# A change to a kernel

A Trainium2 kernel in raw Bass. Each change is traced through the code before it is run; then its result is given, and at the end why.

## The inputs

The reference program's inputs, by name, type and shape:

~~~text
L0_attn_x: float32 [4, 1024, 128]
L0_attn_Wq: float32 [128, 128]
L0_attn_bq: float32 [128]
L0_attn_Wk: float32 [128, 128]
L0_attn_bk: float32 [128]
L0_attn_Wv: float32 [64, 128]
L0_attn_bv: float32 [64]
L0_attn_Wqv: float32 [512, 128]
L0_attn_bqv: float32 [512]
L0_attn_Ws: float32 [1, 40]
L0_attn_bs: float32 [1]
L0_attn_Wf: float32 [128, 128]
L0_attn_bf: float32 [128]
L0_attn_Wr1: float32 [256, 128]
L0_attn_br1: float32 [256]
L0_attn_Wr2: float32 [128, 256]
L0_attn_br2: float32 [128]
L0_attn_g1: float32 [128]
L0_attn_b1: float32 [128]
L0_attn_g2: float32 [128]
L0_attn_b2: float32 [128]
L0_ffn_W1: float32 [512, 128]
L0_ffn_b1: float32 [512]
L0_ffn_W2: float32 [128, 512]
L0_ffn_b2: float32 [128]
~~~

## The kernel

This version passes the check below. Parts that the changes do not touch are left out, as marked.

~~~python
import numpy as np
import concourse.bass as bass
from concourse import mybir
# ... lines 4 to 9 stand in the diff
ds = bass.ds
BATCH, SEQ, DIM = 4, 1024, 128
HEADS, HD, R, QK = 16, 8, 8, 32
HIDDEN, FF = 2 * DIM, 4 * DIM
P = 128
TB = SEQ // P
TILES = BATCH * TB
U = BATCH * HEADS
SLOTS = 4
GROUPS = U // SLOTS
GPB = HEADS // SLOTS
# ... lines 21 to 30 stand in the diff
PAIRS_ALONG = TILES // PAIR - PAIRS_BEFORE
BLOCK_TILES = HALF // P
BLOCKS = TILES // BLOCK_TILES
EPS = 1e-5
LOADS = 1 + PARTS
STORES = 1 + PARTS
DMA = 16
# ... lines 38 to 43 left out
class Resident:
    def __init__(self, nc, ctx):
        def sb(name, shape, dtype=FP32):
            return ctx.enter_context(nc.sbuf_tensor(name, shape, dtype))
# ... lines 48 to 57 left out
        self.minus_half = sb("minus_half", [P, PAIR * PAIRS_BEFORE])
        self.qs_bias = sb("qs_bias", [P, HEADS])
# ... lines 60 to 80 stand in the diff
class Projections:
    def __init__(self, nc, ctx, res, name, ring, turned, qk, v):
        def sb(what, shape, dtype=FP32):
            return [ctx.enter_context(nc.sbuf_tensor(f"{name}_{what}{r}", shape, dtype)) for r in range(ring)]
        self.banks = len(turned)
        def sem(what):
            return ctx.enter_context(nc.semaphore(f"{name}_{what}"))
        self.nc, self.res, self.ring = nc, res, ring
# ... lines 89 to 91 left out
        self.rstd = sb("rstd", [P, 2, PAIR])
        self.shift = sb("shift", [P, 2, PAIR])
# ... lines 94 to 100 stand in the diff
                                                                     sem("z_turned"), sem("xnT_ready"))
# ... lines 102 to 108 stand in the diff
        return n % self.ring if isinstance(n, int) else 0
    def bank_at(self, n):
        return n % self.banks if isinstance(n, int) else 0
    def wait_left(self, engine, done, n, each=1, of=None):
        of = of or self.ring
        if not isinstance(n, int) or n >= of:
            engine.wait_ge(done, each * (n - of + 1))
# ... lines 116 to 135 left out
    def normalize(self, act, n, tile, which):
        res, a = self.res, self.at(n)
# ... lines 138 to 140 left out
        for c in range(PAIR):
            src = (res.x, res.y)[which][:, ds(tile + c, 1), :].rearrange("p t d -> p (t d)")
            dst = (res.y[:, ds(tile + c, 1), :].rearrange("p t d -> p (t d)") if which == 0
                   else self.z[a][:, c, :])
            last = self.nc.scalar.activation(dst, src, ACT.Identity, bias=self.shift[a][:, which, c:c + 1],
                                             scale=self.rstd[a][:, which, c:c + 1])
        last.then_inc((self.y_ready, self.z_ready)[which], 1)
    def take_values(self, dve, n, tile):
        dve.wait_ge(self.v_done, n + 1)
        tiles = self.v_bank[self.bank_at(n)][:, 0:PAIR_COLS].rearrange("p (c w) -> p c w", w=P)
        self.nc.vector.tensor_tensor(self.res.v[:, ds(tile, PAIR), :], tiles[:, :, 0:VW],
# ... lines 152 to 163 stand in the diff
        m, rstd, shift = self.moment[a], self.rstd[a][:, which, :], self.shift[a][:, which, :]
        pool.tensor_tensor(rstd, m[:, which, :, 1], self.res.minus_half[:, 0:PAIR], ALU.pow).then_inc(
            self.power_ready, 1)
        pool.wait_ge(self.power_ready, done)
        pool.tensor_tensor(shift, m[:, which, :, 0], rstd, ALU.mult).then_inc(self.rstd_ready, 1)
    def add_biases(self, pool, n, tile):
        res = self.res
        pool.wait_ge(self.z_ready, n + 1).then_inc(self.stood, 1)
        for all_, row in ((res.y, R_BF), (res.x, R_BR2)):
            t = all_[:, ds(tile, PAIR), :]
            pool.tensor_tensor(t, t, again(res.rows[:, row:row + DIM], PAIR), ALU.add).then_inc(self.biased, 1)
# ... lines 175 to 181 left out
    def qk(self, pe, n):
        pe.wait_ge(self.xnT_ready, n + 1)
        self.wait_left(pe, self.full_ready, n, 2, of=self.banks)
# ... lines 185 to 190 left out
    def values(self, pe, n):
        if self.v_bank is self.qk_bank or self.v_bank[0] is self.qk_bank[0]:
            pe.wait_ge(self.full_ready, 2 * n + 2)
        self.wait_left(pe, self.v_ready, n, of=self.banks)
        for c in range(PAIR):
            for e in COLUMN_TILES:
                last = self.nc.tensor.matmul(self.v_bank[self.bank_at(n)][e, c * P:(c + 1) * P],
                                             self.xnT[self.at(n)][:, c * P + e.start:c * P + e.stop],
                                             self.res.proj[:, :], start=True, stop=True)
        last.then_inc(self.v_done, 1)
    def take_turned(self, act, n):
        act.wait_ge(self.z_turned, n + 1)
        self.wait_left(act, self.v_done, n)
        self.nc.scalar.activation(self.xnT[self.at(n)][:, :], self.turned_bank[self.bank_at(n)][:, 0:PAIR_COLS],
                                  ACT.Identity, bias=self.res.colsT[:, C_B1:C_B1 + 1],
# ... lines 206 to 226 stand in the diff
            queue.dma_start(self.res.q_parts[:, heads, :, cols].rearrange("c h d s -> (h d) c s"),
                            parts[:, :, 0, :]).then_inc(stored, DMA)
        for c in k:
            queue.dma_start(self.res.k_parts[heads, c, :, cols], parts[:, c, 1, :]).then_inc(stored, DMA)
class Mixing:
    def __init__(self, nc, ctx, res):
        def sb(name, shape, dtype=FP32):
            return ctx.enter_context(nc.sbuf_tensor(name, shape, dtype))
        def sem(name):
            return ctx.enter_context(nc.semaphore(name))
        self.nc, self.res = nc, res
# ... lines 238 to 255 left out
    def step(self, dve, G, b, g, what, first=0, end=TB):
        part = slice(first * SLOTS, end * SLOTS)
        flat = lambda x: x[:, :, :].rearrange("p e s -> p (e s)")
        if what == "denominators":
# ... lines 260 to 263 left out
            self.nc.vector.reciprocal(flat(self.rden), flat(self.den)).then_inc(self.rden_ready, 1)
        elif what == "logit sums":
            dve.wait_ge(self.logit_product, G + 1)
            self.nc.vector.tensor_reduce(self.work[:, part, :], self.product[:, part, :, :], AX.X,
                                         ALU.add).then_inc(self.logit_sum, end - first)
# ... lines 269 to 273 left out
        elif what == "query part":
            dve.wait_ge(self.logit_scaled, G + 1)
            self.nc.vector.tensor_tensor(
# ... lines 277 to 279 left out
                .to_broadcast([P, TB, SLOTS, R]), ALU.add).then_inc(self.logit_ready, 1)
# ... lines 281 to 283 left out
        elif what == "shift":
            dve.wait_ge(self.top_ready, G + 1)
            self.nc.vector.tensor_tensor(self.work, self.work, spread(self.top[:, :], R),
                                    ALU.subtract).then_inc(self.logit_shifted, 1)
# ... lines 288 to 326 left out
class FeedForwardWeights:
    def __init__(self, nc, ctx, res):
        def sb(name, shape, dtype=FP32):
            return ctx.enter_context(nc.sbuf_tensor(name, shape, dtype))
        def sem(name):
            return ctx.enter_context(nc.semaphore(name))
        self.nc, self.res = nc, res
# ... lines 334 to 344 left out
    def load(self, sp, a):
        for dst, src in ((self.w1_n[:, :, :], a["W1"].rearrange("(k p) d -> p k d", p=P)),
# ... lines 347 to 349 left out
            sp.dma_start(dst, src).then_inc(self.loaded, DMA)
    def turn_ternary(self, pe, bank):
        pe.wait_ge(self.loaded, DMA * 4)
# ... lines 353 to 358 left out
    def take_ternary(self, act, bank):
        act.wait_ge(self.turned, 1)
        for n, w in enumerate((self.w1T, self.w2T)):
            self.nc.scalar.activation(w[:, :], bank[n][:, :], ACT.Copy).then_inc(self.copied, 1)
# ... lines 363 to 370 left out
    def take_relu(self, act, bank):
        act.wait_ge(self.turned, 2)
        for n, w in enumerate((self.wr1T, self.wr2T)):
            self.nc.scalar.activation(w[:, :], bank[0][:, n * HIDDEN:(n + 1) * HIDDEN],
                                      ACT.Copy).then_inc(self.copied, 1)
# ... lines 376 to 393 left out
    def ternary(self, dve, n):
        w, above, below = (self.w1T, self.w2T)[n][:, :], self.above[:, :], self.below[:, :]
        v, done = self.nc.vector, self.tern_step
        dve.wait_ge(self.scale_ready, 3)
        if n > 0:
            dve.wait_ge(done, 5 * n)
        v.tensor_scalar(above, w, self.scale[:, n, 0:1], None, ALU.is_gt).then_inc(done, 1)
        v.tensor_scalar(below, w, self.scale[:, n, 1:2], None, ALU.is_lt).then_inc(done, 1)
        dve.wait_ge(done, 5 * n + 2)
        v.tensor_tensor(above, above, below, ALU.subtract).then_inc(done, 1)
        dve.wait_ge(done, 5 * n + 3)
        v.tensor_tensor(above, above, w, ALU.subtract).then_inc(done, 1)
        dve.wait_ge(done, 5 * n + 4)
        v.tensor_tensor(w, w, above, ALU.add).then_inc(done, 1)
# ... lines 408 to 413 left out
def turn_tiles(nc, bank, src, identity, done):
    for c in range(BLOCK_TILES):
        last = nc.tensor.transpose(bank[:, c * P:(c + 1) * P], src[:, c, :], identity[:, :])
    last.then_inc(done, 1)
class BlockNorm:
    def __init__(self, nc, ctx, res, name, src):
        def sb(what, shape):
            return ctx.enter_context(nc.sbuf_tensor(f"{name}_{what}", shape, FP32))
        def sem(what):
            return ctx.enter_context(nc.semaphore(f"{name}_{what}"))
        self.nc, self.res, self.src = nc, res, src
# ... lines 425 to 458 left out
class AttentionOutput:
    def __init__(self, nc, ctx, res, mix):
        def sem(name):
            return ctx.enter_context(nc.semaphore(name))
        self.nc, self.res, self.mix = nc, res, mix
# ... lines 464 to 468 left out
    def copy(self, act, j):
        if not isinstance(j, int) or j > 0:
            act.wait_ge(self.turned, j).then_inc(self.stood, 1)
        if not isinstance(j, int):
            act.wait_ge(self.mix.att_done, GROUPS + (j + SEQ // HALF) // BLOCKS).then_inc(self.stood, 1)
        self.nc.scalar.activation(self.att[:, :, :], block_tiles(self.res.att, j), ACT.Copy).then_inc(self.copied, 1)
# ... lines 475 to 477 left out
    def take(self, act, j, bank):
        act.wait_ge(self.turned, j + 1)
        self.nc.scalar.activation(self.attT[:, :], bank[:, :], ACT.Copy).then_inc(self.attT_ready, 1)
# ... lines 481 to 492 left out
def prepare(nc, res, a):
    ctx = ExitStack()
    with ctx:
        def sb(name, shape, dtype=FP32):
            return ctx.enter_context(nc.sbuf_tensor(name, shape, dtype))
        def sem(name):
            return ctx.enter_context(nc.semaphore(name))
# ... lines 500 to 507 left out
        bank = [ctx.enter_context(nc.psum_tensor(f"prep{n}", [P, HALF], FP32)) for n in range(8)]
        project = Projections(nc, ctx, res, "first", PAIRS_BEFORE, turned=bank[0:2], qk=bank[2:4], v=bank[4:6])
        tiles_before = PAIR * PAIRS_BEFORE
# ... lines 511 to 515 left out
        w_turned, cols_turned, w_copied, cols_ready = (sem("w_turned"), sem("cols_turned"), sem("w_copied"),
                                                       sem("cols_ready"))
        ws_summed, selb_ready, qsb_summed, proj_ready = (sem("ws_summed"), sem("selb_ready"), sem("qsb_summed"),
# ... lines 519 to 524 stand in the diff
        cuts = [0, TB // 2, tiles_before, TILES]
        weights = [(wq_n[:, :], a["Wq"]), (wk_n[:, :], a["Wk"]), (wv_n[:, :], a["Wv"]),
                   (wqv_n[:, :, :], a["Wqv"].rearrange("(k p) d -> p k d", p=P))]
        for at, name, n in ((C_BQ, "bq", 1), (C_BK, "bk", 1), (C_G1, "g1", 1), (C_B1, "b1", 1),
                            (C_G2, "g2", 1), (C_B2, "b2", 1), (C_BR1, "br1", HIDDEN // P),
                            (C_FB1, "fb1", FF // P), (C_BQV, "bqv", QK * HEADS // P)):
            weights.append((cols_n[at:at + n, :], a[name].rearrange("(n p) -> n p", p=P)))
# ... lines 532 to 534 left out
        for at, name, n in ((R_BV, "bv", VW), (R_BS, "bs", 1), (R_BF, "bf", DIM), (R_BR2, "br2", DIM),
                            (R_FB2, "fb2", DIM)):
# ... lines 537 to 539 left out
        def _(sp):
            x_tiles = a["x"].rearrange("b (t p) d -> p (b t) d", p=P)
            def load_x(n):
                piece = slice(cuts[n], cuts[n + 1])
                sp.dma_start(res.x[:, piece, :], x_tiles[:, piece, :]).then_inc(x_in[n], DMA)
            load_x(0)
            load_x(1)
            for dst, src in weights[0::2]:
                sp.dma_start(dst, src).then_inc(weights_in, DMA)
# ... lines 549 to 563 stand in the diff
            pool.memset(res.identf[:, :], 0.0).then_inc(cleared, 1)
            pool.memset(res.identb[:, :], 0.0).then_inc(cleared, 1)
# ... lines 566 to 576 left out
            for dst, src in rows:
                pool.dma_start(dst, src).then_inc(rows_in, DMA)
            for n in range(4):
                a_, b_ = cuts[n % 2], cuts[n % 2 + 1]
                pool.wait_ge(var_ready, n + 1)
                pool.tensor_tensor(rstd[:, a_:b_], moment[:, a_:b_, 1], res.minus_half[:, 0:b_ - a_],
# ... lines 583 to 592 stand in the diff
            for dst, src in weights[1::2]:
                act.dma_start(dst, src).then_inc(weights_in, DMA)
            act.wait_ge(cols_turned, 1)
            nc.scalar.activation(res.colsT[:, :], bank[7][:, 0:N_COLS], ACT.Copy).then_inc(cols_ready, 1)
            nc.scalar.activation(res.bq_scaled[:, :], bank[7][:, C_BQ:C_BQ + 1], ACT.Copy,
                                 scale=HD ** -0.5).then_inc(cols_ready, 1)
            act.wait_ge(w_turned, 1)
            nc.scalar.activation(res.qkvT[:, 0:2 * DIM], bank[6][:, 0:2 * DIM], ACT.Copy).then_inc(w_copied, 1)
# ... lines 601 to 615 stand in the diff
        @block.tensor
        def _(pe):
            pe.wait_ge(ident_ready, 4)
            pe.wait_ge(weights_in, DMA * len(weights))
# ... lines 620 to 623 left out
            nc.tensor.transpose(bank[6][:, 3 * DIM:3 * DIM + VW], wv_n[:, :],
                                res.identf[0:VW, 0:VW]).then_inc(w_turned, 1)
# ... lines 626 to 639 left out
            for n in range(2, PAIRS_BEFORE):
                if n + 1 < PAIRS_BEFORE:
# ... lines 642 to 646 left out
            project.values(pe, PAIRS_BEFORE - 2)
            project.values(pe, PAIRS_BEFORE - 1)
            pe.wait_ge(wf_in, DMA)
            nc.tensor.transpose(bank[6][:, 2 * DIM:3 * DIM], wf_n[:, :], res.identf[:, :]).then_inc(wf_turned, 1)
        @block.vector
        def _(dve):
            dve.memset(ones[:, :], 1.0)
            dve.memset(res.proj[:, VW + HEADS:P], 0.0).then_inc(proj_ready, 1)
            def moments(n, which):
                src, done = (res.x, res.y)[which], 2 * which + n + 1
                if which == 0:
                    dve.wait_ge(x_in[n], DMA)
# ... lines 659 to 663 left out
                dve.wait_ge(stats_done, done)
# ... lines 665 to 667 left out
                dve.wait_ge(moments_done, done)
                part = moment[:, cuts[n]:cuts[n + 1], 1]
                nc.vector.tensor_scalar(part, part, EPS, None, ALU.add).then_inc(var_ready, 1)
            def normalize(n, which):
                dve.wait_ge(rstd_ready, 2 * which + n + 1)
                for t in range(cuts[n], cuts[n + 1]):
                    dst = res.y[:, t, :] if which == 0 else project.z[t // PAIR][:, t % PAIR, :]
# ... lines 675 to 686 left out
            dve.wait_ge(weights_in, DMA * len(weights))
# ... lines 688 to 691 left out
            dve.wait_ge(sel_ready, 1)
            for k in range(QK * HEADS // P):
# ... lines 694 to 702 stand in the diff
            dve.wait_ge(qsb_summed, 1)
            dve.wait_ge(rows_in, DMA * len(rows))
            nc.vector.tensor_scalar(res.qs_bias[:, :], bank[7][:, 128:128 + HEADS], QK ** -0.5,
# ... lines 706 to 714 stand in the diff
    ctx = ExitStack()
    with ctx:
        def sb(name, shape, dtype=FP32):
            return ctx.enter_context(nc.sbuf_tensor(name, shape, dtype))
        def pb(name, shape):
# ... lines 720 to 726 stand in the diff
        rowmax = sb("rowmax", [P, 2, TB, 2])
# ... lines 728 to 734 stand in the diff
        col_bank = [pb(f"col_bank{n}", [P, HALF]) for n in range(2)]
        row_bank = [pb(f"row_bank{n}", [P, HALF]) for n in range(2)]
        out_bank = pb("out_bank", [P, HALF])
        logit_bank = pb("logit_bank", [P, HALF])
# ... lines 739 to 744 stand in the diff
        exp_done, max_done, pv_done = sem("exp_done"), sem("max_done"), sem("pv_done")
        high_ready, pieces_ready, max_split = sem("high_ready"), sem("pieces_ready"), sem("max_split")
# ... lines 747 to 752 left out
        mix.work = logit_bank[:, 0:logits].rearrange("p (m r) -> p m r", r=R)
        mix.total_work = logit_bank[:, logits:logits + TB * SLOTS]
        halves = lambda t: t.rearrange("p (c h i) -> p c h i", c=TB // 2, h=2)
        block = ctx.enter_context(nc.Block())
        @block.sync
# ... lines 758 to 764 stand in the diff
                    u = G * SLOTS + s
                    if s == 1 and not first and not last:
                        sp.wait_ge(project.stored, STORES * DMA * (G if along else PAIRS_ALONG))
                        sp.wait_ge(project.v_ready, G if along else PAIRS_ALONG)
                    if not (last and s >= 1):
                        if not (first and s == 0):
# ... lines 771 to 784 left out
            with sp.Fori(PAIRS_ALONG, GROUPS - 1) as G:
                group(G, False, False, False)
# ... lines 787 to 817 stand in the diff
                    last = nc.tensor.matmul(out_bank[ih * VW:(ih + 1) * VW, :], v_op[slot][:, t, :],
                                            halves(prob[:, t, :])[:, :, ih, :], start=(t == 0), stop=(t == TB - 1))
                last.then_inc(pv_done, 1)
            def denominators(u, slot):
                for k in range(2):
                    pe.wait_ge(quad_in[k], DMA * (u + 1))
# ... lines 824 to 842 left out
            def group(G, first, last, along):
                for s in range(SLOTS):
                    u = G * SLOTS + s
                    before = not (first and s == 0)
                    ahead = not (last and s >= 2)
                    Gv, sv, sp_ = (G if s < 2 else G + 1), (s + 2) % SLOTS, (s - 1) % SLOTS
# ... lines 849 to 859 stand in the diff
                            if t == 1 and before:
                                pe.wait_ge(outT_ready, u)
                            values(u, s, t - 1)
                        elif before:
                            values(u - 1, sp_, TB - 1)
                        if t == 2 and not (last and s == SLOTS - 1):
                            if s == 1 and not first:
                                pe.wait_ge(mix.den_ready, G)
                            elif s == 3 and along:
# ... lines 869 to 872 left out
                        if t == 6 and before:
# ... lines 874 to 878 left out
                            elif along and s == 2:
                                pe.wait_ge(project.full_ready, 2 * G + 2)
# ... lines 881 to 889 left out
                        if last and (s, t) == (2, 0):
                            pe.wait_ge(max_done, 2 * TB * U)
# ... lines 892 to 896 left out
                        if last and (s, t) == (3, 3):
                            pe.wait_ge(ffw.scale_ready, 1)
                            joined.turn(pe, 0, row_bank[1])
                        if last and (s, t) == (3, 5):
                            pe.wait_ge(ffw.copied, 4)
                            joined.project(pe, 0, row_bank[0])
                        if along and (s, t) == (2, 4):
                            pe.wait_ge(max_rows_ready, u + 2)
                            project.qk(pe, G)
                        if along and (s, t) == (3, 0):
                            pe.wait_ge(mix_in_ready, u - 1)
# ... lines 908 to 922 stand in the diff
            with pe.Fori(PAIRS_ALONG, GROUPS - 1) as G:
                group(G, False, False, False)
            group(GROUPS - 1, False, True, False)
            values(U - 1, SLOTS - 1, TB - 1)
            pe.wait_ge(mix_in_ready, U - 1)
            turn_out(U - 1)
            denominators(U - 1, SLOTS - 1)
            pe.wait_ge(mix_in_ready, U)
            turn_den(GROUPS - 1)
        @block.scalar
        def _(act):
            def take_out(u, known_free=False):
# ... lines 935 to 937 left out
                nc.scalar.activation(outT[:, :], out_bank[:, :], ACT.Copy).then_inc(outT_ready, 1)
            def take_turned(u, G, slot):
                act.wait_ge(out_turned, u + 1)
                nc.scalar.activation(mix_in[:, ds(G % 2, 1), :, slot, :].rearrange("p g e w -> p (g e) w"),
                                     turn_bank[:, :].rearrange("p (e w) -> p e w", w=VW),
                                     ACT.Copy).then_inc(mix_in_ready, 1)
            def take_den(G):
                act.wait_ge(den_done, SLOTS * G + SLOTS)
                nc.scalar.activation(denT[:, :], den_bank[:, :], ACT.Copy).then_inc(denT_ready, 1)
            def take_rows(w, parity, slot_before, G_before):
                act.wait_ge(max_turned, w + 1)
                if slot_before is not None:
                    act.wait_ge(max_in[slot_before], DMA * (G_before + 1))
                nc.scalar.activation(max_rows[parity][:, :], turn_bank[0:MAX_PARTS * TB, 0:P],
                                     ACT.Copy).then_inc(max_rows_ready, 1)
            def group(G, first, last, along):
                for s in range(SLOTS):
                    u = G * SLOTS + s
                    before = not (first and s == 0)
                    for t in range(TB):
                        for h in range(2):
# ... lines 959 to 961 left out
                            act.wait_ge(col_scored, 2 * TB * u + 2 * t + h + 1)
                            nc.scalar.activation(prob[:, t, h * HALF:(h + 1) * HALF], col_bank[h][:, :],
                                                 ACT.Exp).then_inc(exp_done, 1)
# ... lines 965 to 983 left out
                        if last and (s, t) == (2, 1):
                            ffw.take_ternary(act, row_bank)
                        if last and (s, t) == (2, 6):
                            ffw.take_relu(act, row_bank)
                        if last and (s, t) == (3, 2):
                            joined.copy(act, 0)
                        if last and (s, t) == (3, 4):
                            joined.take(act, 0, row_bank[1])
# ... lines 992 to 1001 stand in the diff
                group(G, False, False, True)
# ... lines 1003 to 1005 left out
            take_out(U - 1)
            take_turned(U - 1, GROUPS - 1, SLOTS - 1)
            take_den(GROUPS - 1)
        @block.vector
        def _(dve):
            def row_max(v, parity, t, h):
                dve.wait_ge(row_scored, 2 * TB * v + 2 * t + h + 1)
                nc.vector.tensor_reduce(rowmax[:, parity, t, h:h + 1], row_bank[h][:, :], AX.X,
                                        ALU.max).then_inc(max_done, 1)
            def split_max(w, parity, step):
                reduce = nc.vector.tensor_reduce
                high, low = max_part(parity, 0), max_part(parity, 1)
                if step == 0:
                    dve.wait_ge(max_done, 2 * TB * w + 2 * TB)
                    reduce(high, rowmax[:, parity, :, :], AX.X, ALU.max)
                    reduce(pieces[:, :, 0], rowmax[:, parity, :, :], AX.X, ALU.max).then_inc(high_ready, 1)
                elif step == 1:
                    dve.wait_ge(high_ready, w + 1)
                    reduce(pieces[:, :, 1], high.unsqueeze(2), AX.X, ALU.max, negate=True).then_inc(pieces_ready, 1)
                else:
                    dve.wait_ge(pieces_ready, w + 1)
                    with nc.allow_low_precision(reason="the low part of a maximum is stored in bfloat16"):
                        reduce(low, pieces[:, :, :], AX.X, ALU.add).then_inc(max_split, 1)
# ... lines 1029 to 1048 left out
            def group(G, first, last, along):
                for s in range(SLOTS):
                    u = G * SLOTS + s
                    before = not (first and s == 0)
                    ahead = not (last and s >= 2)
                    for t in range(TB):
# ... lines 1055 to 1068 left out
                        if last and (s, t) == (3, 7):
                            joined.add(dve, 0, row_bank[0])
                        if along:
                            tile = (G + PAIRS_BEFORE) * PAIR
                            if (s, t) == (0, 2):
                                project.stats(dve, G, tile, 0)
                            elif (s, t) == (0, 3):
                                project.moments(dve, G, 0)
# ... lines 1077 to 1089 stand in the diff
            for v in range(2):
# ... lines 1091 to 1105 left out
        def _(pool):
            def pairs(u, slot, k, known_free):
                pool.wait_ge(exp_done, 2 * TB * u + 4 * k + 4)
                if not known_free:
                    if k % 2 == 0:
                        pool.wait_ge(den_done, u - 1)
                    else:
                        pool.wait_ge(quad_in[k // 2], DMA * u)
                dst = quad[:, slot % 2, k // 2, :] if k % 2 == 0 else addend[:, k // 2, :]
                pool.tensor_tensor(dst, prob[:, 2 * k, :], prob[:, 2 * k + 1, :], ALU.add).then_inc(pair_done, 1)
            def quads(u, slot, k):
                pool.wait_ge(pair_done, TB // 2 * u + 2 * k + 2).then_inc(mix.stood, 1)
                pool.dma_start(quad[:, slot % 2, k, :], addend[:, k, :], accum_op=ALU.add).then_inc(quad_in[k], DMA)
            def group(G, first, along):
                for s in range(SLOTS):
# ... lines 1121 to 1123 left out
                    for k in range(TB // 2):
                        if s == 2 and k == 3 and not first:
                            mix.mix(pool, G - 1)
                        pairs(u, s, k, first and (s == 0 or (s == 1 and k % 2 == 0)))
                        if k % 2 == 1:
                            quads(u, s, k // 2)
                        if along and s == 0 and k == 1:
                            project.rstd_of(pool, G, 0)
                        if along and s == 0 and k == 2:
# ... lines 1133 to 1140 stand in the diff
            group(0, True, True)
            with pool.Fori(1, PAIRS_ALONG) as G:
# ... lines 1143 to 1146 left out
def feed_forward(nc, res, mix, joined, ffw, out):
    ctx = ExitStack()
    with ctx:
        def sb(name, shape, dtype=FP32):
            return ctx.enter_context(nc.sbuf_tensor(name, shape, dtype))
        def sem(name):
            return ctx.enter_context(nc.semaphore(name))
# ... lines 1154 to 1156 left out
        G = GROUPS - 1
# ... lines 1158 to 1176 left out
        def steps(engine, step, extra=None):
# ... lines 1178 to 1186 left out
        def _(sp):
            rows = out.rearrange("b (t p) d -> (b t) p d", p=P)
            def step(k):
                if live(k - 3):
                    sp.wait_ge(y_ready, k - 2)
                    sp.dma_start(rows[ds((k - 3) * T, T)].rearrange("t p d -> p t d"),
                                 y_out[:, :, :]).then_inc(y_stored, DMA)
            steps(sp, step)
            sp.wait_ge(y_stored, DMA * N)
# ... lines 1196 to 1269 left out
        def _(act):
# ... lines 1271 to 1280 left out
            def step(k):
# ... lines 1282 to 1294 left out
                if live(k - 2):
                    act.wait_ge(norm3.turned, k - 1)
                    nc.scalar.activation(x3nT[:, :], turn_bank[:, :], ACT.Copy).then_inc(x3nT_ready, 1)
# ... lines 1298 to 1345 left out
        res = Resident(nc, ctx)
# ... lines 1347 to 1374 left out
~~~

## The check

Each version is built for the chip and then run in the instruction-level simulator with its race detector on. The run must end, and the outputs must be finite and agree with the reference within bounds. A version can fail by a data race, a semaphore race, a deadlock, NaN or inf, wrong values, a read of memory that it has not written, or a refusal by the build. The simulator fills memory that was never written with NaN and refuses most reads of bytes that still belong to an earlier tile.

## Change 1, to the kernel above

~~~diff
--- before.py
+++ after.py
@@ -4,6 +4,8 @@
 from contextlib import ExitStack
 FP32 = mybir.dt.float32
 BF16 = mybir.dt.bfloat16
+FP32R = mybir.dt.float32r
+I32 = mybir.dt.int32
 ALU = mybir.AluOpType
 ACT = mybir.ActivationFunctionType
 AX = mybir.AxisListType
@@ -21,10 +23,13 @@
 VW = R * HD
 COLUMN_TILES = (slice(0, P // 2), slice(P // 2, P))
 HALF = SEQ // 2
-PARTS = 3
+PARTS = 2
+LOW_BITS = 12
 PROD_ROWS = PARTS * PARTS * HD
 MAX_PARTS = 2
-ROWS = PROD_ROWS + MAX_PARTS
+ROW_ROWS = PROD_ROWS + 1
+ROWS = ROW_ROWS + MAX_PARTS
+ROW_TILE = P // 2
 PAIR = 2
 PAIR_COLS = PAIR * P
 PAIRS_BEFORE = TB // PAIR + 1
@@ -60,21 +65,27 @@
         self.rows = sb("rows", [P, N_ROWS])
         self.qkvT = sb("qkvT", [P, 3 * DIM + VW])
         self.proj = sb("proj", [P, P])
-        self.q_op = [sb(f"q_op{s}", [ROWS, SEQ], BF16) for s in range(SLOTS)]
-        self.k_op = [sb(f"k_op{s}", [P, SEQ], BF16) for s in range(SLOTS)]
+        self.q_op = [sb(f"q_op{s}", [P, SEQ]) for s in range(SLOTS // 2)]
+        self.k_op = [sb(f"k_op{s}", [P, SEQ]) for s in range(SLOTS // 2)]
         self.v_op = [sb(f"v_op{s}", [P, TB, VW]) for s in range(SLOTS)]
         self.operands_in = [ctx.enter_context(nc.semaphore(f"operands_in{s}")) for s in range(SLOTS)]
         self.values_in = [ctx.enter_context(nc.semaphore(f"values_in{s}")) for s in range(SLOTS)]
-        self.q_parts = nc.dram_tensor("q_parts", [PARTS, U, HD, SEQ], BF16, kind="Internal").ap()
-        self.k_parts = nc.dram_tensor("k_parts", [U, PARTS, HD, SEQ], BF16, kind="Internal").ap()
+        self.q_parts = nc.dram_tensor("q_parts", [PARTS, U, HD, SEQ], FP32, kind="Internal").ap()
+        self.k_parts = nc.dram_tensor("k_parts", [U, PARTS, HD, SEQ], FP32, kind="Internal").ap()
     def load(self, sp, u, b, slot):
         self.load_scores(sp, u, slot)
         self.load_values(sp, b, slot)
+    def q_rows(self, slot, first, end):
+        at = slot // 2 * ROW_TILE
+        return self.q_op[slot % 2][at + first:at + end, :]
+    def k_rows(self, slot, first, end):
+        at = slot // 2 * ROW_TILE
+        return self.k_op[slot % 2][at + first:at + end, :]
     def load_scores(self, sp, u, slot):
-        sp.dma_start(self.k_op[slot][0:PROD_ROWS, :], self.k_parts[ds(u, 1)].rearrange("u c d s -> u (c d) s")
+        sp.dma_start(self.k_rows(slot, 0, PROD_ROWS), self.k_parts[ds(u, 1)].rearrange("u c d s -> u (c d) s")
                      .to_broadcast([PARTS, PARTS * HD, SEQ])).then_inc(self.operands_in[slot], DMA)
         for m in range(PARTS):
-            sp.dma_start(self.q_op[slot][m * PARTS * HD:(m + 1) * PARTS * HD, :],
+            sp.dma_start(self.q_rows(slot, m * PARTS * HD, (m + 1) * PARTS * HD),
                          self.q_parts[m, ds(u, 1)].to_broadcast([PARTS, HD, SEQ])).then_inc(self.operands_in[slot], DMA)
     def load_values(self, sp, b, slot):
         sp.dma_start(self.v_op[slot][:, :, :], self.v[:, ds(b * TB, TB), :]).then_inc(self.values_in[slot], DMA)
@@ -94,7 +105,7 @@
         self.z = sb("z", [P, PAIR, DIM])
         self.xnT = sb("xnT", [P, PAIR_COLS])
         self.full = sb("full", [P, 2, PAIR_COLS])
-        self.parts = sb("parts", [P, PARTS, 2, PAIR_COLS], BF16)
+        self.parts = sb("parts", [P, PARTS, 2, PAIR_COLS])
         self.stats_done, self.var_ready, self.rstd_ready = sem("stats_done"), sem("var_ready"), sem("rstd_ready")
         self.moment_ready, self.power_ready = sem("moment_ready"), sem("power_ready")
         self.y_ready, self.z_ready, self.z_turned, self.xnT_ready = (sem("y_ready"), sem("z_ready"),
@@ -102,7 +113,7 @@
         self.qk_done, self.full_ready, self.v_done, self.v_ready = (sem("qk_done"), sem("full_ready"),
                                                                     sem("v_done"), sem("v_ready"))
         self.part_ready = [sem(f"part{c}_ready") for c in range(PARTS)]
-        self.rest_ready, self.biased = sem("rest_ready"), sem("biased")
+        self.biased = sem("biased")
         self.stored = sem("stored")
         self.stood = res.stood
     def at(self, n):
@@ -152,12 +163,19 @@
                                      again(self.res.rows[:, R_BV:R_BV + VW], PAIR), ALU.add)
         self.nc.vector.tensor_tensor(self.res.qs[:, ds(tile, PAIR), :], tiles[:, :, VW:VW + HEADS],
                                      again(self.res.qs_bias[:, :], PAIR), ALU.add).then_inc(self.v_ready, 1)
-    def rest(self, engine, n, c):
+    def high(self, engine, n):
         a = self.at(n)
-        engine.wait_ge(self.part_ready[c], n + 1)
-        done = self.rest_ready if c == 0 else self.part_ready[2]
-        dst = self.full[a][:, :, :] if c == 0 else self.parts[a][:, 0, :, :]
-        engine.tensor_tensor(dst, self.full[a][:, :, :], self.parts[a][:, 2 - c, :, :], ALU.subtract).then_inc(done, 1)
+        engine.wait_ge(self.full_ready, 2 * n + 2)
+        self.wait_left(engine, self.stored, n, STORES * DMA)
+        flat = lambda x: x.rearrange("p m w -> p (m w)").bitcast(I32)
+        engine.tensor_tensor(flat(self.parts[a][:, 0, :, :]), flat(self.full[a][:, :, :]),
+                             self.high_mask.bitcast(I32).to_broadcast([P, 2 * PAIR_COLS]),
+                             ALU.bitwise_and).then_inc(self.part_ready[0], 1)
+    def low(self, engine, n):
+        a = self.at(n)
+        engine.wait_ge(self.part_ready[0], n + 1)
+        engine.tensor_tensor(self.parts[a][:, 1, :, :], self.full[a][:, :, :], self.parts[a][:, 0, :, :],
+                             ALU.subtract).then_inc(self.part_ready[1], 1)
     def rstd_of(self, pool, n, which):
         pool.wait_ge(self.var_ready, 2 * n + which + 1)
         a, done = self.at(n), 2 * n + which + 1
@@ -206,21 +224,13 @@
                                   scale=self.res.colsT[:, C_G1:C_G1 + 1]).then_inc(self.xnT_ready, 1)
     def take_qk(self, act, n, m):
         act.wait_ge(self.qk_done, n + 1)
-        self.wait_left(act, self.part_ready[2], n)
+        self.wait_left(act, self.part_ready[1], n)
         self.nc.scalar.activation(self.full[self.at(n)][:, m, :],
                                   self.qk_bank[self.bank_at(n)][:, m * PAIR_COLS:(m + 1) * PAIR_COLS], ACT.Identity,
                                   bias=self.res.bq_scaled[:, :] if m == 0 else self.res.colsT[:, C_BK:C_BK + 1],
                                   scale=HD ** -0.5 if m == 0 else 1.0).then_inc(self.full_ready, 1)
-    def part(self, act, n, c):
-        if c == 0:
-            act.wait_ge(self.full_ready, 2 * n + 2)
-            self.wait_left(act, self.stored, n, STORES * DMA)
-        else:
-            act.wait_ge(self.rest_ready, n + 1)
-        self.nc.scalar.activation(self.parts[self.at(n)][:, 2 - c, :, :], self.full[self.at(n)][:, :, :],
-                                  ACT.Copy).then_inc(self.part_ready[c], 1)
     def store(self, queue, n, pair, q, k, stored):
-        queue.wait_ge(self.part_ready[2], n + 1)
+        queue.wait_ge(self.part_ready[1], n + 1)
         heads, cols = ds(pair // (TB // PAIR) * HEADS, HEADS), ds(pair % (TB // PAIR) * PAIR_COLS, PAIR_COLS)
         parts = self.parts[self.at(n)]
         if q:
@@ -519,6 +529,7 @@
                                                          sem("proj_ready"))
         qsb_ready, wf_turned, wf_copied = sem("qsb_ready"), sem("wf_turned"), sem("wf_copied")
         k_stored, last_stored, last_k_stored = sem("k_stored"), sem("last_stored"), sem("last_k_stored")
+        mask_set = sem("mask_set")
         ones_set, stats_done, moments_done, var_ready, rstd_ready, y_ready = (
             sem("ones_set"), sem("ln_stats_done"), sem("ln_moments_done"), sem("ln_var_ready"),
             sem("ln_rstd_ready"), sem("ln_y_ready"))
@@ -549,15 +560,15 @@
             sp.dma_start(wf_n[:, :], a["Wf"]).then_inc(wf_in, DMA)
             load_x(2)
             for n in range(PAIRS_BEFORE):
-                project.store(sp, n, n, True, [0, 1], project.stored if n < PAIRS_BEFORE - 1 else last_stored)
+                project.store(sp, n, n, True, [0], project.stored if n < PAIRS_BEFORE - 1 else last_stored)
             sp.wait_ge(ones_set, 1)
-            sp.wait_ge(project.stored, DMA * 3 * (PAIRS_BEFORE - 1))
+            sp.wait_ge(project.stored, DMA * 2 * (PAIRS_BEFORE - 1))
             sp.wait_ge(k_stored, DMA * (PAIRS_BEFORE - 1))
             res.load_scores(sp, 0, 0)
             sp.wait_ge(project.v_ready, TB // PAIR)
             res.load_values(sp, 0, 0)
             sp.wait_ge(x_in[2], DMA)
-            sp.wait_ge(last_stored, DMA * 3)
+            sp.wait_ge(last_stored, DMA * 2)
             sp.wait_ge(last_k_stored, DMA)
         @block.gpsimd
         def _(pool):
@@ -583,10 +594,12 @@
                                    ALU.pow).then_inc(rstd_ready, 1)
             pool.wait_ge(rstd_ready, 4)
             for s in range(SLOTS):
-                last = pool.memset(res.k_op[s][64:P, :], -1.0)
+                at = s // 2 * ROW_TILE
+                pool.memset(res.q_op[s % 2][at + PROD_ROWS:at + ROW_TILE, :], 0.0)
+                last = pool.memset(res.k_op[s % 2][at + PROD_ROWS:at + ROW_TILE, :], -1.0)
             last.then_inc(ones_set, 1)
             for n in range(PAIRS_BEFORE):
-                project.store(pool, n, n, False, [2], k_stored if n < PAIRS_BEFORE - 1 else last_k_stored)
+                project.store(pool, n, n, False, [1], k_stored if n < PAIRS_BEFORE - 1 else last_k_stored)
             pool.wait_ge(rows_in, DMA * len(rows))
         @block.scalar
         def _(act):
@@ -601,15 +614,11 @@
             nc.scalar.activation(res.proj[:, 0:VW], bank[6][:, 3 * DIM:3 * DIM + VW], ACT.Copy).then_inc(w_copied, 1)
             act.wait_ge(cols_ready, 2)
             project.take_turned(act, 0)
-            for n in range(PAIRS_BEFORE + 1):
+            for n in range(PAIRS_BEFORE):
                 if n + 1 < PAIRS_BEFORE:
                     project.take_turned(act, n + 1)
-                if n < PAIRS_BEFORE:
-                    for m in range(2):
-                        project.take_qk(act, n, m)
-                    project.part(act, n, 0)
-                if n > 0:
-                    project.part(act, n - 1, 1)
+                for m in range(2):
+                    project.take_qk(act, n, m)
             act.wait_ge(wf_turned, 1)
             nc.scalar.activation(res.qkvT[:, 2 * DIM:3 * DIM], bank[6][:, 2 * DIM:3 * DIM],
                                  ACT.Copy).then_inc(wf_copied, 1)
@@ -694,9 +703,12 @@
                 last = nc.vector.tensor_scalar(sel_b[:, k * SLOTS:(k + 1) * SLOTS], sel[:, :],
                                                res.colsT[:, C_BQV + k:C_BQV + k + 1], None, ALU.mult)
             last.then_inc(selb_ready, 1)
-            project.rest(dve, 0, 0)
-            project.rest(dve, 1, 0)
-            project.rest(dve, 0, 1)
+            dve.memset(bank[7][:, HALF - 1:HALF].bitcast(I32), -(1 << LOW_BITS)).then_inc(mask_set, 1)
+            dve.wait_ge(mask_set, 1)
+            project.high_mask = bank[7][:, HALF - 1:HALF]
+            project.high(dve, 0)
+            project.low(dve, 0)
+            project.high(dve, 1)
             dve.wait_ge(ws_summed, 1)
             nc.vector.tensor_scalar(res.proj[:, VW:VW + HEADS], bank[5][:, 0:HEADS], QK ** -0.5, None,
                                     ALU.mult).then_inc(proj_ready, 1)
@@ -706,9 +718,9 @@
                                     res.rows[:, R_BS:R_BS + 1], ALU.mult, ALU.add).then_inc(qsb_ready, 1)
             dve.wait_ge(qsb_ready, 1)
             for n in range(1, PAIRS_BEFORE):
+                project.low(dve, n)
                 if n + 1 < PAIRS_BEFORE:
-                    project.rest(dve, n + 1, 0)
-                project.rest(dve, n, 1)
+                    project.high(dve, n + 1)
                 project.take_values(dve, n - 1, (n - 1) * PAIR)
             project.take_values(dve, PAIRS_BEFORE - 1, (PAIRS_BEFORE - 1) * PAIR)
 def attention(nc, res, mix, joined, ffw, a):
@@ -720,7 +732,7 @@
             return ctx.enter_context(nc.psum_tensor(name, shape, FP32))
         def sem(name):
             return ctx.enter_context(nc.semaphore(name))
-        q_op, k_op, v_op, operands_in = res.q_op, res.k_op, res.v_op, res.operands_in
+        v_op, operands_in = res.v_op, res.operands_in
         prob = sb("prob", [P, TB, SEQ])
         quad = sb("quad", [P, 2, 2, SEQ])
         addend = sb("addend", [P, 2, SEQ])
@@ -728,7 +740,7 @@
         pieces = sb("pieces", [P, TB, 2])
         max_parts = sb("max_parts", [P, 2, VW], BF16)
         max_part = lambda parity, m: max_parts[:, parity, m * TB:(m + 1) * TB]
-        max_rows = [sb(f"max_rows{n}", [MAX_PARTS * TB, P], BF16) for n in range(2)]
+        max_rows = [sb(f"max_rows{n}", [MAX_PARTS * TB, P]) for n in range(2)]
         onehot = sb("onehot", [P, SLOTS, 32])
         outT = sb("outT", [P, HALF])
         denT = sb("denT", [P, HALF])
@@ -739,6 +751,7 @@
         den_bank = pb("den_bank", [P, HALF])
         turn_bank = pb("turn_bank", [P, HALF])
         project = Projections(nc, ctx, res, "along", 1, turned=[turn_bank], qk=[turn_bank], v=[turn_bank])
+        project.high_mask = logit_bank[:, HALF - 1:HALF]
         max_in = [sem(f"max_in{s}") for s in range(SLOTS)]
         onehot_set = sem("onehot_set")
         col_scored, row_scored = sem("col_scored"), sem("row_scored")
@@ -758,7 +771,7 @@
         def _(sp):
             def put_max(w, slot, parity):
                 sp.wait_ge(max_rows_ready, w + 1)
-                sp.dma_start(q_op[slot][PROD_ROWS:ROWS, :].rearrange("m (t i) -> m t i", t=TB),
+                sp.dma_start(res.q_rows(slot, ROW_ROWS, ROWS).rearrange("m (t i) -> m t i", t=TB),
                              max_rows[parity][:, :]).then_inc(max_in[slot], DMA)
             def group(G, first, last, along):
                 for s in range(SLOTS):
@@ -787,31 +800,23 @@
             group(GROUPS - 1, False, True, False)
         @block.tensor
         def _(pe):
-            def row_scores(v, slot, t, known_free):
-                for h in range(2):
-                    if not known_free:
-                        pe.wait_ge(max_done, 2 * TB * v + 2 * t + h - 1)
-                    for c in range(2):
-                        last = nc.tensor.matmul(row_bank[h][c * VW:(c + 1) * VW, :],
-                                                q_op[slot][0:PROD_ROWS, t * P + c * VW:t * P + (c + 1) * VW],
-                                                k_op[slot][0:PROD_ROWS, h * HALF:(h + 1) * HALF],
-                                                start=True, stop=True)
-                    last.then_inc(row_scored, 1)
+            def row_scores(v, slot, t, h, known_free):
+                if not known_free:
+                    pe.wait_ge(max_done, 2 * TB * v + 2 * t + h - 1)
+                nc.tensor.matmul(row_bank[h][:, :], res.q_rows(slot, 0, ROW_ROWS)[:, t * P:(t + 1) * P].bitcast(FP32R),
+                                 res.k_rows(slot, 0, ROW_ROWS)[:, h * HALF:(h + 1) * HALF].bitcast(FP32R),
+                                 start=True, stop=True).then_inc(row_scored, 1)
             def turn_max(w, parity):
                 pe.wait_ge(max_split, w + 1)
                 pe.wait_ge(max_rows_ready, w)
                 nc.tensor.matmul(turn_bank[0:VW, 0:P], max_parts[:, parity, :], res.identb[:, :],
                                  start=True, stop=True).then_inc(max_turned, 1)
-            def col_scores(u, slot, t, known_free):
-                for h in range(2):
-                    if not known_free:
-                        pe.wait_ge(exp_done, 2 * TB * u + 2 * t + h - 1)
-                    for c in range(2):
-                        last = nc.tensor.matmul(col_bank[h][c * VW:(c + 1) * VW, :],
-                                                k_op[slot][0:ROWS, t * P + c * VW:t * P + (c + 1) * VW],
-                                                q_op[slot][0:ROWS, h * HALF:(h + 1) * HALF],
-                                                start=True, stop=True)
-                    last.then_inc(col_scored, 1)
+            def col_scores(u, slot, t, h, known_free):
+                if not known_free:
+                    pe.wait_ge(exp_done, 2 * TB * u + 2 * t + h - 1)
+                nc.tensor.matmul(col_bank[h][:, :], res.k_rows(slot, 0, ROWS)[:, t * P:(t + 1) * P].bitcast(FP32R),
+                                 res.q_rows(slot, 0, ROWS)[:, h * HALF:(h + 1) * HALF].bitcast(FP32R),
+                                 start=True, stop=True).then_inc(col_scored, 1)
             def values(u, slot, t):
                 pe.wait_ge(exp_done, 2 * TB * u + 2 * t + 2)
                 for ih in range(2):
@@ -849,11 +854,12 @@
                     for t in range(TB):
                         if t == 0:
                             pe.wait_ge(max_in[s], DMA * (G + 1))
-                        col_scores(u, s, t, not before and t == 0)
-                        if ahead:
-                            if t == 0:
-                                pe.wait_ge(operands_in[sv], LOADS * DMA * (Gv + 1))
-                            row_scores(u + 2, sv, t, False)
+                        if ahead and t == 0:
+                            pe.wait_ge(operands_in[sv], LOADS * DMA * (Gv + 1))
+                        for h in range(2):
+                            col_scores(u, s, t, h, not before and t == 0)
+                            if ahead:
+                                row_scores(u + 2, sv, t, h, False)
                         if t > 0:
                             if t == 1:
                                 pe.wait_ge(res.values_in[s], DMA * (G + 1))
@@ -908,15 +914,17 @@
                             project.values(pe, G)
             pe.wait_ge(operands_in[0], LOADS * DMA)
             for t in range(TB):
-                row_scores(0, 0, t, t == 0)
+                for h in range(2):
+                    row_scores(0, 0, t, h, t == 0)
             pe.wait_ge(operands_in[1], LOADS * DMA)
             for t in range(TB):
-                row_scores(1, 1, t, False)
+                for h in range(2):
+                    row_scores(1, 1, t, h, False)
                 if t == 3:
                     pe.wait_ge(max_split, 1)
                     nc.tensor.matmul(turn_bank[0:VW, 0:P], max_parts[:, 0, :], res.identb[:, :],
                                      start=True, stop=True).then_inc(max_turned, 1)
-            pe.wait_ge(onehot_set, 2)
+            pe.wait_ge(onehot_set, 3)
             group(0, True, False, True)
             with pe.Fori(1, PAIRS_ALONG) as G:
                 group(G, False, False, True)
@@ -992,10 +1000,6 @@
                         if along and (s, t) == (2, 5):
                             for m in range(2):
                                 project.take_qk(act, G, m)
-                        if along and (s, t) == (2, 6):
-                            project.part(act, G, 0)
-                        if along and (s, t) == (3, 6):
-                            project.part(act, G, 1)
             take_rows(0, 0, None, 0)
             group(0, True, False, True)
             with act.Fori(1, PAIRS_ALONG) as G:
@@ -1077,13 +1081,16 @@
                             elif (s, t) == (0, 6):
                                 project.stats(dve, G, tile, 1)
                                 project.moments(dve, G, 1)
+                            elif (s, t) == (2, 7):
+                                project.high(dve, G)
                             elif (s, t) == (3, 1):
                                 project.take_values(dve, G, tile)
             dve.memset(ffw.ones[:, :], 1.0)
             dve.sem_inc(att_done, 1)
+            dve.memset(project.high_mask.bitcast(I32), -(1 << LOW_BITS)).then_inc(onehot_set, 1)
             dve.memset(max_parts[:, :, :], 0.0)
             dve.memset(onehot[:, :, :], 0.0).then_inc(onehot_set, 1)
-            dve.wait_ge(onehot_set, 1)
+            dve.wait_ge(onehot_set, 2)
             for s in range(SLOTS):
                 last = dve.memset(onehot[:, s, s:s + 1], 1.0)
             last.then_inc(onehot_set, 1)
@@ -1133,8 +1140,8 @@
                             project.rstd_of(pool, G, 1)
                         if along and s == 1 and k == 2:
                             project.add_biases(pool, G, (G + PAIRS_BEFORE) * PAIR)
-                        if along and s == 3 and k in (0, 2):
-                            project.rest(pool, G, k // 2)
+                        if along and s == 3 and k == 2:
+                            project.low(pool, G)
             for all_, row in ((res.y, R_BF), (res.x, R_BR2)):
                 t = all_[:, 0:PAIR * PAIRS_BEFORE, :]
                 pool.tensor_tensor(t, t, again(res.rows[:, row:row + DIM], PAIR * PAIRS_BEFORE), ALU.add)
~~~

### Trace

**Step 1. The hunks, in order.**
- Constants: dtypes FP32R and I32 appear. PARTS goes from 3 to 2, so PROD_ROWS = 32, ROW_ROWS = 33, ROWS = 35, ROW_TILE = 64, LOADS = STORES = 3.
- `Resident`: two `q_op` and two `k_op` of [128, 1024] FP32. Slots 0 and 1 sit at partition 0, slots 2 and 3 at 64. The DRAM parts become FP32.
- `Projections`: FP32 `parts`; `rest_ready` goes; `high` and `low` replace `rest` and `part`; `take_qk` and `store` wait on `part_ready[1]`.
- `prepare`: store lists and counts, memsets of q and k rows, the ACT loop, a mask in `bank[7]` column 511, the DVE order.
- `attention`: FP32 `max_rows`, a mask in `logit_bank` column 511, one FP32R matmul per bank half, interleaved row and column scores, `onehot_set` counts, places of `high` and `low`.

**Step 2. Row arithmetic.** Do the operand rows give the right product? `load_scores` writes k rows 0..31 from [2, 16, 1024], so row 16m + 8c + d holds part c. The q loop writes 16m..16m+15 with part m repeated. All four pairs (m, c) occur once. k rows 32..63 of each half are -1. q row 32 is 0, and rows 33 and 34 receive the maxima through `res.q_rows(slot, ROW_ROWS, ROWS)`. Row scores use 33 rows, whose last adds 0 · -1. Column scores use 35 and subtract high and low maximum. The algebra holds.

**Step 3. First writers.** Is any row of 0..34 read unwritten? The memset loop covers at = 0, 0, 64, 64 with both tensors, rows at+32 to at+64. Loads cover 0..31. The maxima are guarded by `pe.wait_ge(max_in[s], DMA * (G + 1))`. `ones_set` is raised after the last memset, and the memset rows do not meet the load rows. `put_max` comes in the later block. No gap.

**Step 4. DMA counts.** `store` issues one q DMA and one per k part. On sp each pair gives q + [0] = 2, matching `DMA * 2 * (PAIRS_BEFORE - 1)` and `last_stored, DMA * 2`. Pool's [1] gives one, matching `k_stored`. Along the attention, q plus two k parts is STORES = 3; the call itself is left out. A load raises `operands_in` by one k and two q DMAs, LOADS = 3. The counts agree.

**Step 5. high and low, ring 5 in prepare.** n runs 0..4, so `wait_left` emits nothing. DVE runs high 0, low 0, high 1, then for n = 1: low 1, high 2, take_values 0; for n = 4: low 4, take_values 3. `high(1)` needs `full_ready` 4, where the old `rest(1, 0)` needed ACT's part after the same value. ACT has lost its wait on `rest_ready`, so its chain is only looser. PE's `qk(2)` needs `full_ready` 2, which ACT raises without DVE's `high` or `low`. No cycle appears there.

**Step 6. Ring 1 along the attention.** G = 0: ACT fills `full` at (2, 5), DVE runs `high` at (2, 7) on `full_ready` 2, Pool runs `low` at s = 3, k = 2 on `part_ready[0]` 1, and the store waits on `part_ready[1]` 1. G = 1: `take_qk` waits for `part_ready[1]` ≥ 1, so `low` has finished with `full`, and `high` before it. `high` waits for `stored` ≥ 48 before rewriting `parts`; `low` inherits that order through `part_ready[0]`. G = PAIRS_ALONG - 1 repeats it with 48G. No reuse hazard remains. The block at (3, 6) held only the ACT part, and no printed line waits on `rest_ready` now.

**Step 7. Operand legality of `high`.** Both data operands are int32 views of FP32, [P, 512]; the mask is [P, 1] broadcast, from PSUM. Only one input is in PSUM, which the Trainium skill's PSUM page permits for VectorE. The int32 memset is a 4-byte write, also permitted. The value -4096 is exact in FP32, and its int32 pattern clears 12 low bits. `low` has SBUF operands only, so PSUM does not bar it from Pool. The difference full - high is exact.

**Step 8. The mask's bytes.** Does anyone overwrite column 511? In prepare, printed users of `bank[7]` touch columns 0..N_COLS and 128..143. In attention `mix.work` starts at column 0 with TB·SLOTS·R = 256 entries by its shape, and `total_work` takes 32 more. A start matmul clears written bits, not data. The memset precedes the first `high`, with `mask_set` in one block and `wait_ge(onehot_set, 2)` in the other. PE's wait of 3 matches the three increments.

**Step 9. Bank sharing.** `selb_ready` is raised just before the memset of `bank[7]`. The PE instruction that yields `qsb_summed` writes columns 128..143 of that bank, and nothing printed orders it against the memset or `high(0)` and `high(1)`. The Trainium skill's PSUM page says two engines on one bank and quadrant collide even at disjoint columns. The PE lines that place this write are left out. The bytes are disjoint, so a byte-level detector has nothing; a bank-level one could object. `logit_bank` has a like question with whatever ACT does for the mixing, also unprinted. This stays open as the main risk.

**Step 10. The FP32R matmuls.** Both operands are FP32R views, start at the same partition (0 or 64), K = 33 or 35, M = 128, N = 512: one 2 KiB bank. `col_scores(u, s)` and `row_scores(u + 2, sv)` lie in opposite halves, thus in different row tiles, but write different banks. Reuse of one bank at a slot change waits for `exp_done` or `max_done`, for example `2 * TB * u + 2 * t + h - 1`, which at h = 0 covers the previous tile's h = 0. So no two row tiles meet in a bank. The high part keeps 11 stored mantissa bits; how FP32R rounds the low part the Trainium skill does not say, but that part is already about 2^-11 of the value.

**Step 11. The moved wait.** PE now waits for `operands_in[sv]` before `col_scores(u, s, 0)`. Could that load wait on those scores? Slot sv was last used by u - 2, and `not (last and s >= 1)` fits sp loading u + 3 in trip u. Then u + 2 is issued a trip earlier. The guard lines are left out; the printed ones show no cycle. At u = 0, one bank half at a time, counts advance 1, 2, 3 as `exp_done` and `row_max` expect.

**Step 12. Space.** Operands stay at 16 KiB. `parts` grows 3072 to 4096 bytes per ring entry: 5 KiB in prepare, 1 KiB along, plus 512 bytes of `max_rows`. The total cannot be formed from the printed lines.

**Step 13. Weighing.** Nothing certain was found. The possible faults are the bank sharing of step 9, then space and FP32R rules of the builder. The riskiest new access is the mask read in `high`; its bytes are closed by `dve.wait_ge(mask_set, 1)` and `dve.wait_ge(onehot_set, 2)`. The forecast is a pass, with a bank conflict as the likeliest alternative.

Verdict before the run: it passes the check (chance of passing: 71 in 100).

### Result

The version failed with a data race.

~~~text
PsumBankConflict: PSUM bank conflict (core 0): DVE WRITE(prep7) and the earlier Activation READ(prep7) both use PSUM bank 7, partitions 0-31, and nothing orders them: the earlier instruction is Activation instruction #10 and engine DVE is only synchronized with Activation instructions through #9.
Prior Instruction I-153 : ACT Activation out=[dt.float32@bq_scaled_set:[[1, 128], [1, 1]]] in=[dt.float32@prep7_set:[[512, 128], [1, 1]], 0, 0.3535533905932738, 0] func=ActivationFunctionType.Copy  update:S[cols_ready]++1
Current Instruction I-371 : DVE Memset out=[dt.int32@prep7_set+511:[[512, 128], [1, 1]]] mode=Const constant=4294963200  update:S[mask_set]++1
~~~

## Trying a fix

The message sets the DVE memset I-371 of `bank[7]` column 511 against ACT instruction #10, I-153, which reads `bank[7][:, C_BQ:C_BQ + 1]` into `bq_scaled` and raises `cols_ready` to 2. DVE is ordered only after ACT #9, likely the `colsT` copy. The `full_ready` wait in `high(0)` comes after the memset. Step 9 named the shared bank, but with PE as partner. That partner remains: the write behind `qsb_summed` is unordered with the mask too, so a wait for `cols_ready` alone would be thin. For `logit_bank` the like question with ACT stays open. The mask must leave PSUM. The last column of `res.minus_half` serves both blocks without new space: its width is 10, and printed readers reach columns 0..5 at most. The memsets keep their places and semaphores.

~~~diff
--- before.py
+++ after.py
@@ -704,7 +704,7 @@
                                                res.colsT[:, C_BQV + k:C_BQV + k + 1], None, ALU.mult)
             last.then_inc(selb_ready, 1)
-            dve.memset(bank[7][:, HALF - 1:HALF].bitcast(I32), -(1 << LOW_BITS)).then_inc(mask_set, 1)
+            project.high_mask = res.minus_half[:, PAIR * PAIRS_BEFORE - 1:PAIR * PAIRS_BEFORE]
+            dve.memset(project.high_mask.bitcast(I32), -(1 << LOW_BITS)).then_inc(mask_set, 1)
             dve.wait_ge(mask_set, 1)
-            project.high_mask = bank[7][:, HALF - 1:HALF]
             project.high(dve, 0)
             project.low(dve, 0)
@@ -752,5 +752,5 @@
         turn_bank = pb("turn_bank", [P, HALF])
         project = Projections(nc, ctx, res, "along", 1, turned=[turn_bank], qk=[turn_bank], v=[turn_bank])
-        project.high_mask = logit_bank[:, HALF - 1:HALF]
+        project.high_mask = res.minus_half[:, PAIR * PAIRS_BEFORE - 1:PAIR * PAIRS_BEFORE]
         max_in = [sem(f"max_in{s}") for s in range(SLOTS)]
         onehot_set = sem("onehot_set")
~~~

With the mask in SBUF, neither its memset nor `high` touches a PSUM bank, so both bank pairings vanish and no tensor grows. New risks are a left-out reader of all ten columns of `minus_half`, and the order after its first fill, which likely follows from an earlier DVE wait on `rstd_ready`. Hidden faults in the FP32R matmuls or in space could still show. A pass is more likely than not. Chance of passing: 72 in 100.

The patched version passed the check.

The run confirms that the reported conflict is gone and that the mask works from SBUF; it did not go to a chip. The patch cures the fault and adds no wait. "is unordered with the mask too" guesses at left-out PE lines: likely, not shown. "The mask must leave PSUM" is too strong: the rule asks only that accesses of different engines to one bank and quadrant be ordered, so waits that order all of them would serve as well. No run tested the `logit_bank` hunk alone. Both blocks now share a column of a tensor kept for -0.5; a separate [P, 1] SBUF tensor would avoid that, at some space.

## Why change 1 failed

The rule that decides is the Trainium skill's PSUM page: two engines may not use one bank and quadrant unordered, whatever columns they touch.

Before the change no printed DVE line wrote `bank[7]`. Its printed read there, for `qs_bias`, stands behind `rest`, whose `part_ready[0]` comes from ACT after both of its printed reads of the bank.

On a chip an overlap would raise `PSUM_COLLISION` and could spoil `bq_scaled`; whether the two meet, after four `sel_b` operations, is not run.

The trace in hindsight. Step 8 is true but asks only about bytes: "In prepare, printed users of `bank[7]` touch columns 0..N_COLS and 128..143." Disjoint columns do not settle the mask's placement, since the check counts a PSUM bank conflict as a data race. Both ACT reads of `bank[7]` are printed, with two separate `cols_ready` increments, and no printed DVE wait before the memset covers the second.

Step 9 used the right bank-and-quadrant rule and named the right memset, but looked only at the PE write behind `qsb_summed`. The message does not report the PE pair. The patched version has no mask in `bank[7]` or `logit_bank`, so both doubts of the step go with it.

Step 13 went wrong too: it forecast a pass and called the mask read in `high` the riskiest new access. The reported access is the memset's write, and neither wait that it names orders that write behind ACT's read.

The recounted numbers of steps 2, 4, 6 and 12 hold.

To carry over. When a change parks a constant in a spare column of a PSUM bank, list every engine that reads or writes that bank and quadrant, and find for each the wait that orders it against the new write and reads. Where one semaphore counts several reads of the bank, check which count the new writer is known to have passed.
